# A change to a kernel

A Trainium2 kernel in Tile for eight cores. Each change is traced through the code before it is run; then its result is given, and at the end why.

## The inputs

From the reference program:

~~~python
kernel_name = 'mk_adaln_d1_jaxref_r4_543b01'
~~~

The reference program's inputs, by name, type and shape, before any split over the cores:

~~~text
L0_attn_x: bfloat16 [8, 512, 256]
L0_attn_norm_w: bfloat16 [256]
L0_attn_W_in: bfloat16 [256, 1024]
L0_attn_conv_w: bfloat16 [512, 1, 4]
L0_attn_conv_b: bfloat16 [512]
L0_attn_W_x: bfloat16 [512, 96]
L0_attn_W_dt: bfloat16 [64, 512]
L0_attn_b_dt: bfloat16 [512]
L0_attn_A_log: bfloat16 [512, 16]
L0_attn_D_skip: bfloat16 [512]
L0_attn_W_out: bfloat16 [512, 256]
L0_ffn_Wg: bfloat16 [256, 8]
L0_ffn_gamma: bfloat16 [8, 256]
L0_ffn_beta: bfloat16 [8, 256]
L0_ffn_W1: bfloat16 [8, 256, 1024]
L0_ffn_b1: bfloat16 [8, 1024]
L0_ffn_W2: bfloat16 [8, 1024, 256]
L0_ffn_b2: bfloat16 [8, 256]
L0_c: bfloat16 [8, 256]
L0_wmod: bfloat16 [256, 1536]
~~~

## The kernel

This version passes the check below.

~~~python
from contextlib import ExitStack
import concourse.bass as bass
import concourse.tile as tile
from concourse import mybir
F32 = mybir.dt.float32
BF = mybir.dt.bfloat16
F16 = mybir.dt.float16
ALU = mybir.AluOpType
AF = mybir.ActivationFunctionType
PSUM = bass.MemoryType.PSUM
L, D, DIN, S, R, KC = 512, 256, 512, 16, 64, 4
NE, F = 8, 1024
NF = F // 128
NT = L // 128
ND = DIN // 128
NC = 8
RX = R + 2 * S
CORES = ("core_a", "core_b", "hbm")
def input_shard_spec():
    return {
        "L0_attn_x": (CORES, None, None),
        "L0_c": (CORES, None),
        "L0_ffn_W1": (CORES, None, None),
        "L0_ffn_gamma": (CORES, None),
        "L0_ffn_beta": (CORES, None),
        "L0_ffn_b1": (CORES, None),
    }
def kernel(tc, ins, outs):
    with ExitStack() as es:
        _body(tc, ins, outs[0], es)
def _body(tc, ins, out, es):
    nc = tc.nc
    V, A, G, PE, SP = nc.vector, nc.scalar, nc.gpsimd, nc.tensor, nc.sync
    es.enter_context(nc.allow_non_contiguous_dma(reason="small vectors"))
    W = es.enter_context(tc.tile_pool(name="w", bufs=1))
    K = es.enter_context(tc.tile_pool(name="k", bufs=2))
    K1 = es.enter_context(tc.tile_pool(name="k1", bufs=1))
    K3 = es.enter_context(tc.tile_pool(name="k3", bufs=3))
    DR = es.enter_context(tc.tile_pool(name="dr", bufs=2, space=bass.MemoryType.DRAM))
    PD = es.enter_context(tc.tile_pool(name="pd", bufs=2, space=PSUM))
    PB = es.enter_context(tc.tile_pool(name="pb", bufs=1, space=PSUM))
    PZ = es.enter_context(tc.tile_pool(name="pz", bufs=2, space=PSUM))
    PS = es.enter_context(tc.tile_pool(name="ps", bufs=2, space=PSUM))
    def pd(shape=(128, 4, 128), dt=F32):
        return PD.tile(list(shape), dt, name="pd", tag="pd")
    def ps(shape=(128, 4, 128), dt=F32):
        return PS.tile(list(shape), dt, name="ps", tag="ps")
    def pz(shape=(128, 4, 128), dt=F32):
        return PZ.tile(list(shape), dt, name="pz", tag="pz")
    w1g = W.tile([128, NE, 2 * F], BF, name="w1g")
    every = [W.tile([128, NC, D], BF, name="every%d" % t) for t in range(NT)]
    def after(ins, *prev):
        for q in prev:
            tc.add_manual_dep(ins.ins, q.ins.name, mybir.DependencyInfo(mybir.DependencyClass.NoSync, mybir.DependencyReason.DATA),
                              reason="table order")
        return ins
    state = {"set": None, "users": []}
    def use_set(name):
        p = after(A.preload_act_table_set(name), *state["users"])
        state["set"], state["users"] = p, []
    def in_set(ins):
        state["users"].append(after(ins, state["set"]))
    cc = es.enter_context(tc.collective(replica_groups=[list(range(NC))], shared_outs=[w1g[:]] + [e[:] for e in every], sems=1 + NT))
    use_set("silu_and_others")
    def load(shape, src, name, eng=SP, dt=BF, pool=W, tag=None):
        t = pool.tile(shape, dt, name=name, tag=tag or name)
        eng.dma_start(t[:], src)
        return t
    x_sb = W.tile([128, NT, D], BF, name="x_sb")
    xsrc = ins["L0_attn_x"][0].rearrange("(t p) d -> p t d", p=128)
    c_sb = load([128, 2], ins["L0_c"][0].rearrange("(k p) -> p k", p=128), "c_sb")
    wmod = W.tile([128, 2, 1536], BF, name="wmod")
    wms = ins["L0_wmod"].rearrange("(k p) m -> p k m", p=128)
    SP.dma_start(wmod[:, :, 0:512], wms[:, :, 0:512])
    SP.dma_start(x_sb[:, 0, :], xsrc[:, 0, :])
    w_in = load([128, 2, 2 * DIN], ins["L0_attn_W_in"].rearrange("(k p) m -> p k m", p=128), "w_in")
    nw = load([128, 2], ins["L0_attn_norm_w"].rearrange("(k p) -> p k", p=128), "nw", A)
    cw_in = load([128, ND, KC], ins["L0_attn_conv_w"].rearrange("(k p) o t -> p k (o t)", p=128), "cw_in", A)
    cbr = load([ND, 128], ins["L0_attn_conv_b"].rearrange("(k p) -> k p", p=128), "cbr")
    w_x = load([128, ND, RX], ins["L0_attn_W_x"].rearrange("(k p) m -> p k m", p=128), "w_x")
    w_dt = load([R, DIN], ins["L0_attn_W_dt"][:, :], "w_dt")
    bdr = load([ND, 128], ins["L0_attn_b_dt"].rearrange("(k p) -> k p", p=128), "bdr")
    al = load([128, ND, S], ins["L0_attn_A_log"].rearrange("(k p) s -> p k s", p=128), "al")
    SP.dma_start(x_sb[:, 1:, :], xsrc[:, 1:, :])
    w1 = load([128, 2, F], ins["L0_ffn_W1"][0].rearrange("(k p) f -> p k f", p=128), "w1")
    gam = load([128, 2], ins["L0_ffn_gamma"][0].rearrange("(k p) -> p k", p=128), "gam")
    bet = load([128, 2], ins["L0_ffn_beta"][0].rearrange("(k p) -> p k", p=128), "bet")
    b1 = load([1, F], ins["L0_ffn_b1"][:, :], "b1")
    dsk = load([128, ND], ins["L0_attn_D_skip"].rearrange("(k p) -> p k", p=128), "dsk")
    SP.dma_start(wmod[:, :, 512:], wms[:, :, 512:])
    w_out = load([128, ND, D], ins["L0_attn_W_out"].rearrange("(k p) m -> p k m", p=128), "w_out")
    wg = load([128, 2, NE], ins["L0_ffn_Wg"].rearrange("(k p) e -> p k e", p=128), "wg")
    b2 = load([NE, D], ins["L0_ffn_b2"][:, :], "b2")
    w2 = []
    def load_w2(tag):
        e = len(w2)
        w2.append(load([128, NF, D], ins["L0_ffn_W2"][e].rearrange("(k p) d -> p k d", p=128), "w2_%d" % e, tag=tag))
    for e in range(4):
        load_w2("w2_%d" % e)
    ones = W.tile([128, 128], F32, name="ones")
    V.memset(ones[:], 1.0)
    mhalf = W.tile([128, 3], F32, name="mhalf")
    V.memset(mhalf[:], -0.5)
    eps5 = W.tile([128, 1], F32, name="eps5")
    V.memset(eps5[:], 1e-5)
    eps6 = W.tile([128, 1], F32, name="eps6")
    V.memset(eps6[:], 1e-6)
    ind = W.tile([ND, ND, 128], BF, name="ind")
    G.affine_select(out=ind[:], in_=ones[0:ND, :].unsqueeze(1).to_broadcast([ND, ND, 128]), compare_op=ALU.is_equal, fill=0.0, base=0,
                    pattern=[[-1, ND], [0, 128]], channel_multiplier=1)
    inv = W.tile([1, 128], BF, name="inv")
    V.memset(inv[:], 1.0 / D)
    ident_f = W.tile([128, 128], F32, name="ident_f")
    G.affine_select(out=ident_f[:], in_=ones[:], compare_op=ALU.is_equal, fill=0.0, base=0, pattern=[[-1, 128]], channel_multiplier=1)
    ident = W.tile([128, 128], BF, name="ident")
    V.tensor_copy(ident[:], ident_f[:])
    xi = W.tile([128, ND, L + KC - 1], BF, name="xi")
    G.memset(xi[:, :, 0:KC - 1], 0.0)
    def diag(dst, col, n):
        G.affine_select(out=dst, in_=col.unsqueeze(2).to_broadcast([128, n, 128]), compare_op=ALU.is_equal, fill=0.0, base=0,
                        pattern=[[0, n], [-1, 128]], channel_multiplier=1)
    th_c = W.tile([128, 2], F32, name="th_c")
    in_set(A.activation(th_c[:], c_sb[:], AF.Tanh, scale=0.5))
    sc = W.tile([128, 2], F32, name="sc")
    V.scalar_tensor_tensor(sc[:], th_c[:], 1.0, c_sb[:], ALU.add, ALU.mult)
    scf = K1.tile([128, 2, 128], F32, name="scf", tag="ot")
    scr = W.tile([128, 4, 128], BF, name="scr")
    for k in range(2):
        V.tensor_scalar(scf[:, k, :], ones[:], sc[:, k:k + 1], 0.5, ALU.mult, ALU.mult)
    V.tensor_copy(scr[:, 0:2, :], scf[:])
    V.tensor_sub(scr[:, 2:4, :], scf[:], scr[:, 0:2, :])
    mod = W.tile([128, 4, D], F32, name="mod")
    def modrows(j):
        p = PB.tile([128, 512], F32, name="pacc" if j == 2 else "py")
        for k in range(4):
            PE.matmul(p[:], scr[:, k, :], wmod[:, k % 2, j * 512:(j + 1) * 512], start=(k == 0), stop=(k == 3))
        return p
    p = modrows(0)
    sa = W.tile([128, D], F32, name="sa")
    ca1 = W.tile([128, D], F32, name="ca1")
    V.tensor_scalar_add(ca1[:], p[:, D:], 1.0)
    A.copy(sa[:], p[:, 0:D])
    win = W.tile([128, 2, 2 * DIN], BF, name="win")
    nw32 = W.tile([128, 2], F32, name="nw32")
    V.tensor_copy(nw32[:], nw[:])
    for k in range(2):
        A.activation(win[:, k, :], w_in[:, k, :], AF.Copy, scale=nw32[:, k:k + 1])
    cdiag = W.tile([128, ND * KC, 128], BF, name="cdiag")
    diag(cdiag[:], cw_in[:].rearrange("p a b -> p (a b)"), ND * KC)
    Aneg = W.tile([128, ND, S], F32, name="Aneg")
    xnT = W.tile([128, 2, L], BF, name="xnT")
    hga = W.tile([128, NT, D], F32, name="hga")
    szg = W.tile([128, NT, ND, 128], BF, name="szg")
    xc = W.tile([128, NT, ND, 128], BF, name="xc")
    xd = W.tile([RX, L], BF, name="xd")
    dts, uTs = {}, {}
    tsl = lambda t: slice(t * 128, (t + 1) * 128)
    def pre_ln(t0, t1):
        n = t1 - t0
        mv = K.tile([128, 3, 2], F32, name="mv1")
        for t in range(t0, t1):
            st = K.tile([128, 6], F32, name="st1")
            V.bn_stats(st[:], x_sb[:, t, :])
            V.bn_aggr(mv[:, t - t0, :], st[:])
        rs = K.tile([128, 3], F32, name="rs1")
        V.tensor_scalar_add(rs[:, 0:n], mv[:, 0:n, 1], 1e-5)
        G.tensor_tensor(rs[:, 0:n], rs[:, 0:n], mhalf[:, 0:n], ALU.pow)
        yield
        ss = K.tile([128, 3], F32, name="ss1")
        for t in range(t0, t1):
            j = t - t0
            xh = K1.tile([128, D], F32, name="xh1")
            V.tensor_scalar(xh[:], x_sb[:, t, :], mv[:, j, 0:1], rs[:, j:j + 1], ALU.subtract, ALU.mult)
            V.tensor_mul(xh[:], xh[:], ca1[:])
            V.tensor_add(hga[:, t, :], xh[:], sa[:])
            sq = K1.tile([128, D], BF, name="sq1")
            A.activation(sq[:], hga[:, t, :], AF.Square, accum_out=ss[:, j:j + 1])
            yield
        V.tensor_scalar(ss[:, 0:n], ss[:, 0:n], 1.0 / D, 1e-5, ALU.mult, ALU.add)
        G.tensor_tensor(ss[:, 0:n], ss[:, 0:n], mhalf[:, 0:n], ALU.pow)
        for t in range(t0, t1):
            xn = K1.tile([128, D], BF, name="xn1")
            V.tensor_scalar_mul(xn[:], hga[:, t, :], ss[:, t - t0:t - t0 + 1])
            p = (pz if t else ps)([128, 2, 128], BF)
            for k in range(2):
                PE.transpose(p[:, k, :], xn[:, k * 128:(k + 1) * 128], ident[:])
            V.tensor_copy(xnT[:, :, tsl(t)], p[:])
            yield
    def proj_x(t, pool):
        p = pool()
        for k in range(ND):
            for j in range(2):
                PE.matmul(p[:, k, :], win[:, j, tsl(k)], xnT[:, j, tsl(t)], start=(j == 0), stop=(j == 1))
        return p
    def put_x(t, p):
        A.copy(xi[:, :, KC - 1 + t * 128:KC - 1 + (t + 1) * 128], p[:])
    def proj_z(t, pool):
        p = pool()
        for k in range(ND):
            for j in range(2):
                PE.matmul(p[:, k, :], win[:, j, DIN + k * 128:DIN + (k + 1) * 128], xnT[:, j, tsl(t)], start=(j == 0), stop=(j == 1))
        return p
    def conv(t, pool):
        p = pool()
        PE.matmul(p[:], cbr[:], ind[:], start=True, stop=False)
        for k in range(ND):
            for j in range(KC):
                PE.matmul(p[:, k, :], cdiag[:, k * KC + j, :], xi[:, k, t * 128 + j:t * 128 + j + 128], start=False, stop=(k == ND - 1 and j == KC - 1))
        return p
    def silu(dst, p):
        in_set(A.activation(dst, p[:], AF.Silu))
    def pre_dt(t):
        p = ps([RX, 128])
        for k in range(ND):
            PE.matmul(p[:], w_x[:, k, :], xc[:, t, k, :], start=(k == 0), stop=(k == ND - 1))
        yield
        V.tensor_copy(xd[:, tsl(t)], p[:])
        p = ps()
        PE.matmul(p[:], bdr[:], ind[:], start=True, stop=False)
        yield
        for k in range(ND):
            PE.matmul(p[:, k, :], w_dt[:, tsl(k)], xd[0:R, tsl(t)], start=False, stop=(k == ND - 1))
        p2 = ps([128, S])
        PE.matmul(p2[:], xd[:, tsl(t)], ident[0:RX, R:R + S], start=True, stop=True)
        crep = creps[t] = K.tile([128, S, 128], BF, name="crep")
        cd = DR.tile([S, 128], BF, name="cd")
        SP.dma_start(cd[:], xd[R + S:R + 2 * S, tsl(t)])
        SP.dma_start(crep[:], cd[:].unsqueeze(0).to_broadcast([128, S, 128]))
        yield
        bt = K1.tile([128, S], BF, name="bt")
        V.tensor_copy(bt[:], p2[:])
        xm = K1.tile([128, ND, 128], F32, name="xm")
        V.tensor_scalar_min(xm[:], p[:], 40.0)
        yield
        A.activation(xm[:], xm[:], AF.Exp)
        in_set(A.activation(xm[:], xm[:], AF.Ln, bias=ones[:, 0:1]))
        bd = bds[t] = K.tile([128, S, 128], BF, name="bd")
        diag(bd[:], bt[:], S)
        yield
        dt = dts[t] = K.tile([128, ND, 128], F32, name="dt")
        V.tensor_max(dt[:], p[:], xm[:])
        u = K1.tile([128, ND, 128], BF, name="u")
        V.tensor_mul(u[:], dt[:], xc[:, t])
        yield
        p = ps([128, ND, 128], BF)
        for k in range(ND):
            PE.transpose(p[:, k, :], u[:, k, :], ident[:])
        yield
        uTs[t] = K.tile([128, DIN], BF, name="uT")
        V.tensor_copy(uTs[t][:], p[:].rearrange("p k d -> p (k d)"))
        yield
    bds, creps = {}, {}
    hls, dAs, crs, pys, pds, hss, hcs = {}, {}, {}, {}, {}, {}, {}
    def exps(g):
        i, q = divmod(g, 4)
        t, k = divmod(i, ND)
        if q == 0:
            dAs[i] = K3.tile([128, S, 128], F16, name="dA")
        dA = dAs[i]
        for s in range(q * 4, q * 4 + 4):
            A.activation(dA[:, s, :], dts[t][:, k, :], AF.Exp, scale=Aneg[:, k, s:s + 1])
    def first(g):
        i, q = divmod(g, 4)
        t, k = divmod(i, ND)
        dA = dAs[i]
        if t == 0:
            V.memset(dA[:, q * 4:q * 4 + 4, 0:1], 0.0)
        elif q == 3:
            crs[i] = K.tile([128, S], BF, name="cr")
            V.tensor_mul(crs[i][:], dA[:, :, 0], hls[t - 1, k][:])
            V.memset(dA[:, :, 0:1], 0.0)
    def dbu(g):
        i, q = divmod(g, 4)
        t, k = divmod(i, ND)
        qs = slice(q * 4, q * 4 + 4)
        p = pds[g] = pd()
        PE.matmul(p[:], uTs[t][:, tsl(k)], bds[t][:, qs, :], start=True, stop=(t == 0))
        if t > 0:
            PE.matmul(p[:, :, 0], ident[:], crs[i][:, qs], start=False, stop=True)
    def scan(g):
        i, q = divmod(g, 4)
        t, k = divmod(i, ND)
        if q % 2 == 0:
            hss[g // 2] = K3.tile([128, 8, 128], BF, name="hs")
        hs = hss[g // 2]
        a = (q % 2) * 4
        V.tensor_tensor_scan(hs[:, a:a + 4, :].rearrange("p a b -> p (a b)"), dAs[i][:, q * 4:q * 4 + 4, :].rearrange("p a b -> p (a b)"),
                             pds[g][:].rearrange("p a b -> p (a b)"), 0.0, ALU.mult, ALU.add)
    def hmulc(m):
        i, q = divmod(m, 2)
        t, k = divmod(i, ND)
        hs = hss[m]
        if t < NT - 1:
            if q == 0:
                hls[t, k] = K.tile([128, S], BF, name="hl%d" % k)
            G.tensor_copy(hls[t, k][:, q * 8:q * 8 + 8], hs[:, :, 127])
        hc = hcs[m] = K3.tile([128, 8, 128], BF, name="hc")
        (V if m >= NG // 2 - 2 else G).tensor_mul(hc[:], hs[:], creps[t][:, q * 8:q * 8 + 8, :])
    def ysum(m):
        i, q = divmod(m, 2)
        t, k = divmod(i, ND)
        if k == 0 and q == 0:
            pys[t] = PB.tile([128, ND, 128], F32, name="py")
        py = pys[t]
        if q == 0:
            PE.matmul(py[:, k, :], ddiag[:, k, :], xc[:, t, k, :], start=True, stop=False)
        for s in range(8):
            PE.matmul(py[:, k, :], ident[:], hcs[m][:, s, :], start=False, stop=(q == 1 and s == 7))
    x1s, h2s, xes, cwTs, r2s = {}, {}, {}, {}, {}
    def rstd(var, eps, name):
        r = K.tile([128, 1], F32, name=name)
        in_set(A.activation(r[:], var, AF.Ln, bias=eps[:]))
        A.activation(r[:], r[:], AF.Exp, scale=-0.5)
        return r
    def post(t):
        yg = K1.tile([128, ND, 128], BF, name="yg")
        V.tensor_mul(yg[:], pys[t][:], szg[:, t])
        yield
        po = ps([128, D])
        for k in range(ND):
            PE.matmul(po[:], yg[:, k, :], w_out[:, k, :], start=(k == 0), stop=(k == ND - 1))
        yield
        x1 = K.tile([128, D], F32, name="x1")
        V.tensor_add(x1[:], po[:], hga[:, t, :])
        st = K1.tile([128, 6], F32, name="st2")
        mv = K.tile([128, 2], F32, name="mv2")
        V.bn_stats(st[:], x1[:])
        V.bn_aggr(mv[:], st[:])
        yield
        rs = rstd(mv[:, 1:2], eps5, "rs2")
        yield
        h2 = K1.tile([128, D], F32, name="h2")
        V.tensor_scalar(h2[:], x1[:], mv[:, 0:1], rs[:], ALU.subtract, ALU.mult)
        E2 = V
        E2.tensor_mul(h2[:], h2[:], cb1)
        E2.tensor_add(h2[:], h2[:], sb)
        yield
        p = ps([128, 2, 128])
        for k in range(2):
            PE.transpose(p[:, k, :], h2[:, tsl(k)], ident_f[:])
        st = K.tile([128, 6], F32, name="st3")
        mv = K.tile([128, 2], F32, name="mv3")
        V.bn_stats(st[:], h2[:])
        V.bn_aggr(mv[:], st[:])
        yield
        h2T = K1.tile([128, 2, 128], F32, name="h2T")
        V.tensor_copy(h2T[:], p[:])
        rs3 = rstd(mv[:, 1:2], eps6, "rs3")
        yield
        p = ps([128, NE])
        for k in range(2):
            PE.matmul(p[:], h2T[:, k, :], wg32[:, k, :], start=(k == 0), stop=(k == 1))
        xh3 = K1.tile([128, D], F32, name="xh3")
        V.tensor_scalar(xh3[:], h2[:], mv[:, 0:1], rs3[:], ALU.subtract, ALU.mult)
        xp = K1.tile([128, D], BF, name="xp")
        V.tensor_scalar_add(xp[:], xh3[:], 1.0)
        yield
        scs = K1.tile([128, NE], F32, name="scs")
        V.tensor_copy(scs[:], p[:])
        m8 = K.tile([128, 8], F32, name="m8")
        V.max(m8[:], scs[:])
        nm = K.tile([128, 1], F32, name="nm")
        V.tensor_scalar_mul(nm[:], m8[:, 0:1], -1.0)
        yield
        ex = K.tile([128, NE], F32, name="ex")
        A.activation(ex[:], scs[:], AF.Exp, bias=nm[:])
        yield
        sm = K.tile([128, 1], F32, name="sm")
        V.scalar_tensor_tensor(ex[:], scs[:], m8[:, 1:2], ex[:], ALU.is_ge, ALU.mult, accum_out=sm[:])
        V.reciprocal(sm[:], sm[:])
        cw = K.tile([128, NE], BF, name="cw")
        V.tensor_scalar_mul(cw[:], ex[:], sm[:])
        yield
        dg = K1.tile([128, NE, 128], BF, name="dg")
        diag(dg[:], cw[:], NE)
        p = ps([NE, 128])
        PE.matmul(p[:], cw[:], ident[:], start=True, stop=True)
        yield
        cwT = K.tile([NE, 128], BF, name="cwT")
        V.tensor_copy(cwT[:], p[:])
        xe = K.tile([128, 2, NE, 128], BF, name="xe")
        xes[t], cwTs[t], r2s[t] = xe, cwT, x1
        for q in range(2):
            pp = [ps(), ps()]
            for k in range(2):
                PE.matmul(pp[k][:], xp[:, tsl(k)], dg[:, q * 4:q * 4 + 4, :], start=True, stop=True)
            yield
            V.tensor_copy(xe[:, 0, q * 4:q * 4 + 4, :], pp[0][:])
            A.copy(xe[:, 1, q * 4:q * 4 + 4, :], pp[1][:])
            if q == 0:
                if t == 0:
                    cc.wait_inc(cc.sems[0], 16, acquire=[w1g[:]])
                moe_q.append(moe(t))
            yield
        G.tensor_mul(h2[:], h2[:], gb)
        G.tensor_add(x1[:], h2[:], x1[:])
        yield
    paccs, moe_q = {}, []
    def moe(t):
        pacc, xe = PB.tile([128, D], F32, name="pacc"), xes[t]
        def second(m, hb):
            e, q = divmod(m, 2)
            for j in range(4):
                ft = q * 4 + j
                PE.matmul(pacc[:], hb[:, j, :], w2[e][:, ft, :], start=False, stop=(e == NE - 1 and ft == NF - 1))
        def relu(m):
            hb = hbs[m] = K3.tile([128, 4, 128], BF, name="hb")
            A.activation(hb[:], pm.pop(m)[:], AF.Relu)
        pm, hbs, n = {}, {}, 2 * NE
        for m in range(n + 2):
            if m < n:
                e, q = divmod(m, 2)
                p = pm[m] = pz()
                for j in range(4):
                    ft = q * 4 + j
                    for k in range(2):
                        PE.matmul(p[:, j, :], w1g[:, e, k * F + ft * 128:k * F + (ft + 1) * 128], xe[:, k, e, :], start=(k == 0), stop=(k == 1))
            if 0 < m <= n:
                relu(m - 1)
            if m == 2:
                PE.matmul(pacc[:], cwTs[t][:], b2[:], start=True, stop=False)
            if m > 1:
                second(m - 2, hbs[m - 2])
            yield
        paccs[t] = pacc
        fin(t)
        yield
    def fin(t):
        ot = K1.tile([128, D], F32, name="ot")
        FE = V if t == NT - 1 else G
        V.tensor_mul(ot[:], paccs[t][:], gb)
        ob = K.tile([128, D], BF, name="ob")
        FE.tensor_add(ob[:], ot[:], r2s[t][:])
        cc.remote_dma_broadcast_einops(every[t][:], ob[:], remote_sem=cc.sems[1 + t], repeat="R p f -> S p R f")
    def put(t):
        cc.wait_inc(cc.sems[1 + t], 16, acquire=[every[t][:]])
        SP.dma_start(out[:, tsl(t), :].rearrange("r p d -> p r d"), every[t][:])
    sb, cb1, ga, gb = mod[:, 1, :], mod[:, 2, :], mod[:, 0, :], mod[:, 3, :]
    wg32 = W.tile([128, 2, NE], F32, name="wg32")
    def fold_m():
        gam32 = W.tile([128, 2], F32, name="gam32")
        V.tensor_copy(gam32[:], gam[:])
        bmg = W.tile([128, 2], F32, name="bmg")
        V.tensor_sub(bmg[:], bet[:], gam32[:])
        V.tensor_scalar_mul(bmg[:], bmg[:], 1.0 / D)
        mfold = W.tile([128, 2, 2, 128], BF, name="mfold")
        for kp in range(2):
            for k in range(2):
                if k == kp:
                    V.tensor_scalar(mfold[:, kp, k, :], ident_f[:], gam32[:, k:k + 1], bmg[:, k:k + 1], ALU.mult, ALU.add)
                else:
                    V.tensor_scalar_mul(mfold[:, kp, k, :], ones[:], bmg[:, kp:kp + 1])
        yield
        folds.append(mfold)
    folds = []
    def fold_w1():
        mfold = folds[0]
        w1m = K1.tile([128, 2, F], BF, name="w1m", tag="win_raw")
        for k in range(2):
            for hf in range(2):
                p = pz([128, 512])
                sl = slice(hf * 512, hf * 512 + 512)
                for kp in range(2):
                    PE.matmul(p[:], mfold[:, kp, k, :], w1[:, kp, sl], start=(kp == 0), stop=False)
                PE.matmul(p[:], inv[:], b1[:, sl], start=False, stop=True)
                yield
                if hf:
                    A.copy(w1m[:, k, sl], p[:])
                else:
                    V.tensor_copy(w1m[:, k, sl], p[:])
                yield
        cc.remote_dma_broadcast_einops(w1g[:], w1m[:].rearrange("p k f -> p (k f)"), remote_sem=cc.sems[0], repeat="R p f -> S p R f")
        load_w2("w1")
        yield
    def mod_rest():
        for j in (1, 2):
            p = modrows(j)
            A.copy(mod[:, 2 * j - 2:2 * j, :], p[:].rearrange("p (a d) -> p a d", a=2))
            yield
        V.tensor_scalar_add(cb1, cb1, 1.0)
    def clampgate(g):
        sg = K1.tile([128, D], F32, name="cgs", tag="xh3")
        V.tensor_scalar(sg[:], g, 0.0, 2.0, ALU.is_ge, ALU.mult)
        ab = K1.tile([128, D], F32, name="cga", tag="ot")
        V.scalar_tensor_tensor(ab[:], g, -1.0, g, ALU.mult, ALU.max)
        V.tensor_scalar_max(ab[:], ab[:], 0.25)
        V.scalar_tensor_tensor(g, sg[:], -1.0, ab[:], ALU.add, ALU.mult)
    def gates():
        for tag in ("wmod", "cdiag", "win"):
            load_w2(tag)
        clampgate(ga)
        yield
        clampgate(gb)
        yield
        for k in range(ND):
            V.tensor_mul(w_out[:, k, :], w_out[:, k, :], ga)
            yield
        V.tensor_copy(wg32[:], wg[:])
    def hga_rest(t):
        G.tensor_mul(hga[:, t, :], hga[:, t, :], ga)
        yield
        G.tensor_add(hga[:, t, :], hga[:, t, :], x_sb[:, t, :])
        yield
    def run(*gens):
        for g in gens:
            for _ in g:
                pass
    def chain(*gens):
        for g in gens:
            yield from g
    warm = W.tile([128, 512], BF, name="warm")
    V.memset(warm[:], 0.0)
    wp = pd()
    with tc.high_priority(offset=-3000):
        for _ in range(24):
            PE.matmul(wp[:], warm[:, 0:128], warm[:], start=True, stop=True)
    with tc.high_priority(offset=-250):
        run(mod_rest(), fold_m())
    dskb = W.tile([128, ND], BF, name="dskb")
    V.tensor_copy(dskb[:], dsk[:])
    ddiag = W.tile([128, ND, 128], BF, name="ddiag")
    diag(ddiag[:], dskb[:], ND)
    LA, NG = 6, 64
    run(pre_ln(0, 1))
    p = proj_x(0, ps)
    put_x(0, p)
    pc = conv(0, ps)
    silu(xc[:, 0], pc)
    pzz = proj_z(0, ps)
    silu(szg[:, 0], pzz)
    run(pre_ln(1, NT))
    for t in range(1, NT):
        put_x(t, proj_x(t, pz))
    use_set("natural_log_exp_and_others")
    in_set(A.activation(Aneg[:], al[:], AF.Exp))
    V.tensor_scalar_mul(Aneg[:], Aneg[:], -1.0)
    with tc.high_priority(offset=300):
        run(pre_dt(0))
    dbu(0)
    for g in range(LA):
        exps(g)
    pcs, pzs = {}, {}
    for t, pool in ((1, pz), (2, ps), (3, None)):
        pcs[t] = conv(t, pool or (lambda: PB.tile([128, ND, 128], F32, name="pacc")))
        pzs[t] = proj_z(t, pool or (lambda: PB.tile([128, ND, 128], F32, name="py")))
    E = mybir.EngineType
    es.enter_context(tc.manual_schedule(engines={E.PE, E.Activation, E.DVE, E.Pool}))
    use_set("silu_and_others")
    for t in range(1, NT):
        silu(xc[:, t], pcs[t])
    for t in range(1, NT):
        silu(szg[:, t], pzs[t])
    use_set("natural_log_exp_and_others")
    sides = [(1, gates()), (5, pre_dt(1)), (8, fold_w1()), (0, hga_rest(0)), (17, pre_dt(2)), (24, hga_rest(1)), (33, pre_dt(3)), (40, hga_rest(2)), (44, hga_rest(3))]
    post_q = iter(())
    credit = 0.0
    def step_side(g):
        while sides and sides[0][0] <= g:
            try:
                next(sides[0][1])
                return
            except StopIteration:
                sides.pop(0)
    def step_moe():
        while moe_q:
            try:
                next(moe_q[0])
                return
            except StopIteration:
                moe_q.pop(0)
    ne, nf = LA, 0
    def more_exps(n, cap):
        nonlocal ne
        while n and ne < min(cap, NG) and ne // 16 in dts and not (ne // 16 > 0 and ne // 16 not in uTs):
            exps(ne)
            ne += 1
            n -= 1
    def more_first(upto):
        nonlocal nf
        while nf < upto:
            first(nf)
            nf += 1
    for g in range(NG):
        ready = ne
        step_side(g)
        next(post_q, None)
        if g + 1 < NG:
            if g >= 15 and nf < (g + 1) // 4 * 4 + 4:
                run(*([x[1] for x in sides[:1]] if (g + 1) // 16 not in uTs else []))
                more_exps(4, (g + 1) // 4 * 4 + 4)
                more_first((g + 1) // 4 * 4 + 4)
            dbu(g + 1)
        more_exps(1, g + LA + 1)
        more_first(ready if g > 12 else g + 1)
        scan(g)
        if g % 3 == 2:
            more_exps(1, g + LA + 1)
        if g < 16:
            step_side(g)
        next(post_q, None)
        if g % 2:
            hmulc(g // 2)
            if g >= 3:
                m = g // 2 - 1
                ysum(m)
                if m % 8 == 7:
                    run(post_q)
                    post_q = post(m // 8)
        credit += 1.05
        while credit >= 1:
            credit -= 1
            step_moe()
    run(post_q)
    step_moe()
    step_moe()
    ysum(NG // 2 - 1)
    post_q = post(NT - 1)
    n = 0
    while next(post_q, 1) != 1:
        n += 1
        if n % 3:
            step_moe()
    while moe_q:
        step_moe()
    for t in range(NT):
        put(t)
~~~

## The check

Each version is built for the chip and then run in the instruction-level simulator with its race detector on. The run must end, and the outputs must be finite and agree with the reference within bounds. A version can fail by a data race, a semaphore race, a deadlock, NaN or inf, wrong values, a read of memory that it has not written, or a refusal by the build. The simulator fills memory that was never written with NaN and refuses most reads of bytes that still belong to an earlier tile. Tile gives a tile its slot at its first write; tiles of one tag take their slots in the order in which the code first writes them, while other ready work may be reordered; a deadlock over slots is found when the kernel is built. The race detector takes semaphore waits and drains, with what follows from them, as order. Queue order serves between TensorE's matmuls and transposes, except in the row-tile case below; on another engine it does not order a compute instruction's write after an earlier compute instruction's read, whatever the distance. It also counts as data races, when nothing orders them, two engines on one PSUM bank and 32-partition quadrant, reads included; two matmuls from different row tiles of one tiling mode into one bank and quadrant; and two Pool instructions in which different Q7 cores both read or both write the same 16 partitions, the cores being counted from each operand's start partition. A wait on an engine's compute instruction covers its earlier compute instructions. Most reads of SBUF or PSUM bytes last written under another tensor's name are refused, padding included.

## Change 1, to the kernel above

~~~diff
--- before.py
+++ after.py
@@ -237,6 +237,9 @@
         bd = bds[t] = K.tile([128, S, 128], BF, name="bd")
         diag(bd[:], bt[:], S)
         yield
+        if t == 1:
+            yield
+            yield
         dt = dts[t] = K.tile([128, ND, 128], F32, name="dt")
         V.tensor_max(dt[:], p[:], xm[:])
         u = K1.tile([128, ND, 128], BF, name="u")
@@ -462,6 +465,7 @@
                 sl = slice(hf * 512, hf * 512 + 512)
                 for kp in range(2):
                     PE.matmul(p[:], mfold[:, kp, k, :], w1[:, kp, sl], start=(kp == 0), stop=False)
+                yield
                 PE.matmul(p[:], inv[:], b1[:, sl], start=False, stop=True)
                 yield
                 if hf:
@@ -551,7 +555,7 @@
     for t in range(1, NT):
         silu(szg[:, t], pzs[t])
     use_set("natural_log_exp_and_others")
-    sides = [(1, gates()), (5, pre_dt(1)), (8, fold_w1()), (0, hga_rest(0)), (17, pre_dt(2)), (24, hga_rest(1)), (33, pre_dt(3)), (40, hga_rest(2)), (44, hga_rest(3))]
+    sides = [(1, gates()), (5, pre_dt(1)), (0, hga_rest(0)), (8, fold_w1()), (17, pre_dt(2)), (24, hga_rest(1)), (33, pre_dt(3)), (40, hga_rest(2)), (44, hga_rest(3))]
     post_q = iter(())
     credit = 0.0
     def step_side(g):
@@ -584,6 +588,8 @@
         ready = ne
         step_side(g)
         next(post_q, None)
+        if 18 <= g < 24:
+            next(post_q, None)
         if g + 1 < NG:
             if g >= 15 and nf < (g + 1) // 4 * 4 + 4:
                 run(*([x[1] for x in sides[:1]] if (g + 1) // 16 not in uTs else []))
~~~

### Trace

1. Diff in order. Hunk 1: `pre_dt(1)` gains two yields after `diag(bd[:], bt[:], S)`, so its `ps` tile `p` and its `xm` stay open longer. Hunk 2: `fold_w1` gains a yield between the `mfold` matmuls and the `inv` matmul that close one `pz` bank. Hunk 3: `hga_rest(0)` moves before `fold_w1` in `sides`. Hunk 4: a third `next(post_q, None)` for g = 18..23. No tile, shape or semaphore is added; only emission order moves.

2. Side timetable, two steps per g below 16 and one after. `gates()` yields six times at g = 1..3 and ends at g = 4. `pre_dt(1)` now yields ten times, g = 5..9: `dts[1]` at g = 8, `uTs[1]` at g = 9. `hga_rest(0)` runs at g = 10. `fold_w1` has 4×3+1 = 13 yields: g = 11..15 give ten, g = 16 and 17 two, and the broadcast with `load_w2("w1")` comes at g = 18. `pre_dt(2)` runs g = 19..26, `hga_rest(1)` at g = 27 and 28. `pre_dt(3)` still starts at 33.

3. Does an exp or `dbu` lack its producer? Exp 16 is first allowed at g = 10 (cap g+7 = 17), after `uTs[1]`. Exp 32 is first allowed at g = 26, where `step_side` has just filled `uTs[2]`. `dbu(32)` comes at g = 31. `ne` never falls behind.

4. Does `hga_rest(0)` come too early? It needs `ga`, clamped at g = 1, and `x_sb`. Its reader, `V.tensor_add(x1[:], po[:], hga[:, t, :])`, is at g = 18. The `w_out` products are also finished by g = 3.

5. Can the split group in `fold_w1` be damaged? Between its matmuls PE writes only pd, py or ps tiles. The Trainium skill's PSUM page limits the `first_mm` clear to the output's own bank, and two live tiles do not share one. The next `pz` users, in `moe`, begin at g = 22, after the last copy at g = 17.

6. Is `cc.wait_inc(cc.sems[0], 16, acquire=[w1g[:]])` now ahead of the send? `post(0)` is created at the end of g = 17. At three steps per g, its step 14, holding the wait, falls at g = 22; the send is at g = 18. Every core sends first. `w2[7]` is appended at g = 18 too; its index order 4,5,6 then 7 holds, and `w1` was last read on PE at g = 17.

7. The open question is `ps`, two slots, shared by `post(0)` and `pre_dt(2)` under in-order queues.
 g = 18: `po` written and read.
 g = 19: the `w_x` tile, then the h2 transposes: two live.
 g = 20: `xd` copy frees the first; the `bdr` tile opens; `h2T` frees the transposes; the gate scores are written and read.
 g = 21: `p2` opens beside the `bdr` tile. Post step 12 then wants a third for `PE.matmul(p[:], cw[:], ident[:], ...)`.

8. Does that third tile deadlock? It waits for `V.tensor_copy(bt[:], p2[:])`, the side step of g = 22. On DVE what precedes it is `scan(21)` and the `cw` work, whose matmuls all precede the stalled one. PE merely stalls until `bt` is copied.

9. g = 22, step 13: `pp = [ps(), ps()]` while the `bdr` tile lives until the `tensor_max` of g = 24. One free slot serves both in turn: `pp[0]` follows the `cwT` copy; `pp[1]` waits for `V.tensor_copy(xe[:, 0, ...], pp[0][:])`, which needs only `pp[0]`. Step 15's pair does the same: its first waits for the ACT copy of `pp[1]`; its second waits for the DVE copy at g = 23. Before that copy DVE has only `scan(22)`, whose `dbu(22)` is earlier on PE. ACT has the Exp and Ln of `xm`, fed by DVE at g = 22. No cycle closes.

10. Is `moe(0)`, starting at g = 22, fed? Its m = 0 reads expert 0 of `xe`, copied in step 14; expert 4 is read at about g = 30 and copied at g = 23. `pacc` held `pcs[3]`, consumed by an early silu. `pys[1]` opens at g = 19, after the `yg` read of g = 18. `crep` and `bd` for t = 2 reuse t = 0 slots whose last readers are at g = 15 or before.

11. Hunk 1's longer hold at g = 7..8 meets no other `ps` user, since `post_q` is empty until g = 18. The riskiest new access is the `pp[1]` write with one slot pinned by the `bdr` tile; the DVE copy of `pp[0]`, independent of it, closes it. Forecast: the changes cost stalls and should leave the values intact.

Verdict before the run: it passes the check (chance of passing: 86 in 100).

### Result

The version passed the check.

## Why change 1 passed

A near version deadlocked:

~~~text
concourse.bass_interp.DeadlockException: Deadlock detected!
 Core 0 deadlocked waiting for Sem101 (collective_0_88), sem=0 is_ge 16 in instruction I-5075
 Core 0 deadlocked waiting for Sem107 (DVE_88), sem=150 is_ge 157 in instruction I-1274
 Core 4 dea
~~~

From that version to this one:

~~~diff
--- before.py
+++ after.py
@@ -466,7 +466,6 @@
                 for kp in range(2):
                     PE.matmul(p[:], mfold[:, kp, k, :], w1[:, kp, sl], start=(kp == 0), stop=False)
-                    yield
+                yield
                 PE.matmul(p[:], inv[:], b1[:, sl], start=False, stop=True)
-                yield
                 yield
                 if hf:
~~~

The weak place is the order between the send of `w1m` and the first `moe` matmul, which reads `w1g`. `cc.wait_inc(cc.sems[0], 16, acquire=[w1g[:]])` only declares a count; the later readers of `w1g` wait for it. Under `manual_schedule` PE keeps the emitted order, so every `fold_w1` matmul must precede that reader.

Here `fold_w1` has 4×3+1 = 13 yields: from g = 11 its last matmul falls at g = 16, its last copy at g = 17 and its send at g = 18. `moe(0)` starts at the end of g = 22. The single `yield` after the `kp` loop keeps this margin.

The near version has two yields inside that loop and two after `PE.matmul(p[:], inv[:], ...)`: five per half, 21 in all, with the send at g = 26. At g = 22 it is at step 17, the last half's second `mfold` matmul; the closing `inv` matmul comes at g = 23, behind the `moe` matmul on PE. That matmul waits for 16, and no core can send until its own `inv` matmul has run. The message's `collective_0_88`, `sem=0 is_ge 16`, fits: no increment landed. I-5075 is likely that matmul; the DVE wait of I-1274 is likely a follower.

On a chip. No chip run of this version is shown, and a pass in the simulator leaves that open.

The trace in hindsight. The forecast was right. Step 6 decided it: send at g = 18, reader at g = 22, recounted and correct. The margin belongs there, not at the `pp[1]` slot that step 11 ranks riskiest.

Step 6 is false in "`w1` was last read on PE at g = 17": its last reader is the tenth step, at g = 15; g = 17 holds only the copy. Its "holding the wait" is a declaration; the `moe` matmul waits.

Step 9 is false in "DVE has only `scan(22)`": `more_first(28)` also emits `first(27)`, a multiply into `crs` and a memset, ahead of `scan(22)`. Their inputs come from earlier instructions, so no cycle follows.

The result settles the `ps` doubts of steps 7 to 9.

To carry over. When yields are added to a generator that ends in a broadcast, count the trip of its last matmul and of the send against the first reader of the broadcast buffer on the same in-order queue; if the reader is emitted ahead of that matmul, every core waits for itself.
